# A change to a kernel

A Trainium2 kernel in raw Bass. Each change is traced through the code before it is run; then its result is given, and at the end why.

## The inputs

From the reference program:

~~~python
kernel_name = 'mk_adj_resnorm_d2_adj_r2_a765ba'
_drawn_inputs = setup_inputs
def setup_inputs(seed: int=0):
    np.random.seed(seed)
    _w = jnp.asarray
    def _rec_inputs():
        import jax
        import jax.numpy as jnp
        _gk = jax.random.key(seed)
        x = -0.0005207 + 1.001 * jax.random.normal(jax.random.fold_in(_gk, 1), (2048, 256), jnp.float32)
        _w = (1.0 + jnp.arange(2048, dtype=jnp.float32)) ** (-0.5)
        _w = _w / _w.mean()
        _pij = jnp.clip(0.00195312 * _w[:, None] * _w[None, :], 0.0, 1.0)
        _a = jax.random.uniform(jax.random.fold_in(_gk, 2), (2048, 2048)) < _pij
        adj = _a.astype(jnp.int32)
        return (x, adj)
    x, adj = _rec_inputs()
    def _L0_gnn_setup():
        import jax, jax.numpy as jnp
        import numpy as np
        HEAD_SIZE = 8
        QK_DIM = 256
        V_DIM = 256
        N = 2048
        ATT_DIM = QK_DIM // HEAD_SIZE
        SCALE = ATT_DIM ** (-0.5)
        NEG_FILL = jnp.float32(-9000000000000000.0)
        key = jax.random.key(seed)
        k1, k2, k3, k4 = jax.random.split(key, 4)
        x1 = jax.random.normal(k1, (N, QK_DIM), dtype=jnp.float32)
        x2 = jax.random.normal(k2, (N, QK_DIM), dtype=jnp.float32)
        v = jax.random.normal(k3, (N, V_DIM), dtype=jnp.float32)
        adj = jax.random.randint(k4, (N, N), 0, 2, dtype=jnp.int32)
        return {'x1': x1, 'x2': x2, 'v': v, 'adj': adj}
    _L0_gnn_all = _L0_gnn_setup()
    _L0_gnn_in = {k: v for k, v in _L0_gnn_all.items() if k in ('x2', 'v')}
    del _L0_gnn_all
    def _L1_gnn_setup():
        import jax, jax.numpy as jnp
        import numpy as np
        B, IN_F, OUT_F, H = (1024, 256, 256, 8)
        D = OUT_F // H
        key = jax.random.key(seed)
        ks = jax.random.split(key, 4)
        x = jax.random.normal(ks[0], (B, IN_F), dtype=jnp.float32)
        W_w = jax.random.normal(ks[1], (OUT_F, IN_F), dtype=jnp.float32) * (1.0 / np.sqrt(IN_F))
        W_b = jnp.zeros((OUT_F,), dtype=jnp.float32)
        a = jax.random.normal(ks[2], (2 * D, 1), dtype=jnp.float32) * 0.1
        adj = jax.random.randint(ks[3], (B, B), 0, 2, dtype=jnp.int32)
        return {'x': x, 'adj': adj, 'W_w': W_w, 'W_b': W_b, 'a': a}
    _L1_gnn_all = _L1_gnn_setup()
    _L1_gnn_in = {k: v for k, v in _L1_gnn_all.items() if k in ('W_w', 'W_b', 'a')}
    del _L1_gnn_all
    return {'x': x, 'adj': adj, 'L0_gnn_x2': _L0_gnn_in['x2'], 'L0_gnn_v': _L0_gnn_in['v'], 'L1_gnn_W_w': _L1_gnn_in['W_w'], 'L1_gnn_W_b': _L1_gnn_in['W_b'], 'L1_gnn_a': _L1_gnn_in['a']}
def setup_inputs(seed=0):
    import zlib
    import numpy as np
    out = dict(_drawn_inputs(seed))
    spreads = {'L1_gnn_W_b': (0.0, 0.1)}
    factors = {}
    for name, (base, spread) in spreads.items():
        noise = np.random.default_rng([zlib.crc32(name.encode()), seed]).standard_normal(out[name].shape)
        drawn = base * np.exp(spread * noise) if base else spread * noise
        out[name] = jnp.asarray(drawn.astype(out[name].dtype))
    for name, factor in factors.items():
        out[name] = (out[name] * factor).astype(out[name].dtype)
    return out
~~~

## The kernel

This version passes the check below. Parts that the changes do not touch are left out, as marked.

~~~python
from contextlib import ExitStack
import concourse.bass as bass
from concourse import mybir
F32 = mybir.dt.float32
BF16 = mybir.dt.bfloat16
I32 = mybir.dt.int32
I16 = mybir.dt.int16
ALU = mybir.AluOpType
ACT = mybir.ActivationFunctionType
AX_X = mybir.AxisListType.X
ts = bass.ts
P = 128
H = 8
SLOPE = 0.2
EPS = 1e-5
NEG0 = 9000000000000000.0
NEG1 = 1000000000.0
STEPS = (1 + 3 * H + 5, 1 + 5 * H + 8)
ELU_AT = 1 + 5 * H + 1
BIG = 2.0 ** 100
TINY = 1e-30
TOP = 8
RUN = 16
RING = (24, 44)
TURNED = 24
WEIGHTED = (3, 10)
PLACES_AHEAD = 64
CHUNKS = (16, 8, 6, 5, 5, 4, 4, 4, 4, 4, 3, 3, 3, 3, 3, 3)
SEGS = (16,) + (8,) * 2 + (4,) * 7 + (2,) * 6
BIG_TILE = 0
GROUPS = ((1,), (0,), (10, 11, 12, 13), (6, 7, 8, 9), (4, 5), (2, 3), (14, 15))
KEEP = (24, 0, 16, 16, 24, 24, 16)
BIG_GROUP = 1
REACH = (32, 128, 32, 32, 32, 32, 32)
RUN_ON = 10
LAND_ON = 4
TURN_ON = 7
AHEAD = 1.5
FORESIGHT = 0.1
V_FIRST = 15
LATER = {"rows": 20.0, ("weigh", 0): 20.0, ("sums", 0): 2.0, ("fill", 0): 2.0, "flags": -20.0, "evac": 5.0, ("diagonal", 0): 5.0,
# ... lines 42 to 44 left out
    def __init__(self, eng, sem, base=0):
        self.eng, self.sem, self.base, self.n = eng, sem, base, 0
    def did(self, ins):
        ins.then_inc(self.sem, 1)
        self.n += 1
    def wait(self, but=0):
        if self.base + self.n - but > 0:
            self.eng.wait_ge(self.sem, self.base + self.n - but)
# ... lines 53 to 108 left out
    def reporting(self, b):
        return b + self.reports[b:].index(True)
    def reports_by(self, b):
        return sum(self.reports[:self.reporting(b) + 1])
    def weighed_into(self, b):
        n0 = self.batch0[1, 0]
        return b % WEIGHTED[0] if b < n0 else (b - n0) % WEIGHTED[1]
    def place_before(self, b):
        return max([i for i in range(b) if self.weighed_into(i) == self.weighed_into(b)], default=None)
    def behind(self, q, by=RUN_ON):
        return sum(self.q0[g] + self.C[g] + by <= q for g in range(len(GROUPS)))
    def pieces_by(self, g):
        return sum(len(self.pieces[i]) for i in range(g + 1))
    def group_of_k(self, k):
        return [g for g in range(len(GROUPS)) if self.k0[g] <= k][-1]
    def group_of_q(self, q):
        return [g for g in range(len(GROUPS)) if self.q0[g] <= q][-1]
    def tile_in_group(self, g, c):
        return [i for i, t in enumerate(GROUPS[g]) if self.c_first[t] <= c][-1]
    def found_by(self, q):
        g = self.group_of_q(q)
        if g == BIG_GROUP:
            return g + (q - self.q0[g]) // 4 + 1
        return g + 1 + (3 if g > BIG_GROUP else 0)
    def ended_in(self, layer, g, i):
        c0, m = self.batches[layer, g][i]
        return [self.k0[g] + j for j, t in enumerate(GROUPS[g]) if c0 < self.c_first[t] + CHUNKS[t] <= c0 + m]
class Order:
    def __init__(self):
        self.stages, self.last = {}, {}
    def put(self, engine, time, rank, stage, *after, lag=0.08, holds=None, frees=None):
        after = {a for a in after if a}
        rank += LATER.get(stage[:2], LATER.get(stage[0], 0.0))
        if stage[0] in self.last:
            after.add(self.last[stage[0]])
        self.last[stage[0]] = stage
        self.stages[stage] = (engine, time, rank, after, lag, holds, frees)
    def chains(self, followers):
        open_ends = {stage: len(followers.get(stage, [])) for stage in self.stages}
        done = [stage for stage, n in open_ends.items() if n == 0]
        chain = {}
        for stage in done:
            engine, time, _, after, lag, _, _ = self.stages[stage]
            chain[stage] = time + max((chain[f] + (0.0 if self.stages[f][0] == engine else lag) for f in followers.get(stage, [])), default=0.0)
            for a in after:
                open_ends[a] -= 1
                if open_ends[a] == 0:
                    done.append(a)
        return chain
    def flat(self):
        followers, missing, ready = {}, {}, {}
        for stage, (_, _, _, after, _, _, _) in self.stages.items():
# ... lines 161 to 172 left out
        def earliest(stage):
            holds = self.stages[stage][5]
            return max(ready[stage], free[holds]) if holds else ready[stage]
# ... lines 176 to 195 left out
def all_stages(plan):
    NG, NK, NQ = len(GROUPS), len(plan.order), plan.n_chunks
    o = Order()
    put = o.put
    parts_of = [4 if SEGS[t] > 4 else 2 for t in plan.order]
    where = [(layer, g, i) for layer in range(2) for g in range(NG) for i in range(len(plan.batches[layer, g]))]
    def last_rows(k):
        return ("rows", k, parts_of[k] - 1, parts_of[k])
    def piece(i):
        return [p for g in range(NG) for p in plan.pieces[g] if p[1] == i][0]
    def listed(q):
        g = plan.group_of_q(q)
        return ("find_big", (q - plan.q0[g]) // 4 * 4 + 3) if g == BIG_GROUP else ("find", g)
    def turned(layer, q):
        if layer:
            return ("choose", q)
        return [("copy_edges", a, m) for g in range(NG) for a, m in plan.quads[g] if a <= q < a + m][0]
    def last_pens(name, g):
        return (name, g, len(plan.pen_turns[g]) - 1)
    def scored(b):
        _, g, i = where[b]
        return ("score", 0, g, i // 2 * 2)
    def last_sums(layer, k):
        return ("sums",) + [w for w in where if w[0] == layer and k in plan.ended_in(*w)][0]
    def list_stages(g):
        n, k0, rank = len(GROUPS[g]), plan.k0[g], g - AHEAD
        for k in range(k0, k0 + n):
            big = plan.order[k] == BIG_TILE
            put("SP", 0.5, rank, ("load", k), ("sign", k - 2) if k >= 2 else None, lag=5.0)
            put("ACT", 2.5, rank - 0.2, ("sign", k), ("load", k), last_rows(k - 2) if k >= 2 else None)
            for p in range(parts_of[k]):
                time = (3.0 if big else 0.66 if parts_of[k] == 4 else 1.25) + (2.5 if big else (0.8 if KEEP[g] == 16 else 1.2) if p == parts_of[k] - 1 else 0.0)
                kept_free = g and not big and p == parts_of[k] - 1
                put("DVE", time, rank, ("rows", k, p, parts_of[k]), ("sign", k), ("pack", g - 1) if kept_free else None, ("check", g - 1 - (g - 1 == BIG_GROUP)) if kept_free else None)
        put("ACT", 0.4, rank - 0.2, ("count", g), ("sign", k0 + n - 1))
        put("POOL", 0.25, rank, ("filled", g), ("sign", k0 + n - 1))
# ... lines 232 to 250 left out
    def gather_stages(layer, g):
        for q in range(plan.q0[g], plan.q0[g] + plan.C[g]):
            after = [("weigh",) + where[plan.batch_of[layer, q - RING[layer]]]] if q >= RING[layer] else []
            if layer == 0:
                after += [listed(q), ("mean_v", 3) if q >= V_FIRST else None]
            else:
                after += [("store", NK - 1), ("weigh",) + where[len(where) // 2 - 1], ("back", 1, plan.behind(q) - 1) if plan.behind(q) else None,
                          ("turn", 1, plan.behind(q, TURN_ON) - 1) if plan.behind(q, TURN_ON) else None]
            put("POOL", 1.25, 100 * layer + g, ("gather", layer, q), *after, lag=2.0 if layer else 3.1)
    def edge_stages(layer, g):
        n, rank = layer * NG + g, 100 * layer + g
        early = rank - (1.3 if layer else 0.3)
        b0, nb = plan.batch0[layer, g], len(plan.batches[layer, g])
        last = ("weigh",) + where[b0 + nb - 1]
# ... lines 265 to 299 left out
    def tile_stages(layer, k, rank):
        end = last_sums(layer, k)
        if layer == 0:
# ... lines 303 to 308 left out
            put("ACT", 0.65, rank - 0.3, ("copy_norm", k), ("turn_norm", k), ("project", k - 2) if k >= 2 else None, frees=bank)
            put("PE", 1.5 if k < 8 else 1.95, rank - 0.2, ("project", k), ("copy_norm", k), None if bank is None else ("evac", k - 1) if k else ("copy_big", CHUNKS[BIG_TILE] - 1))
            put("ACT", 0.45, rank - 0.3, ("evac", k), ("project", k), ("store", k - 2) if k >= 2 else None)
            put("SP", 0.5, rank - 2, ("store", k), ("evac", k), lag=2.2)
            g = plan.group_of_k(k)
            if k == plan.k0[g] + len(GROUPS[g]) - 1:
                put("POOL", 0.7, rank - 0.3, ("spread", g), ("evac", k))
        else:
            put("DVE", 0.7, rank - 0.2, ("norm_a", k), end, ("emit", k - 4) if k >= 4 else ("normed", NK - 4 + k))
            put("ACT", 0.9, rank - 0.3, ("elu", k), ("norm_a", k), ("norm_b", k - 2) if k >= 2 else None)
            put("DVE", 0.95, rank - 0.2, ("norm_b", k), ("elu", k))
            put("ACT", 1.0, rank - 0.3, ("spread_of_b", k), ("norm_b", k))
            if k % 2:
                put("ACT", 0.5, rank - 0.3, ("guess", k // 2), ("spread_of_b", k))
                put("DVE", 0.8, rank - 0.3, ("refine", k // 2), ("guess", k // 2))
            put("ACT", 0.6, rank - 0.3, ("emit", k), ("refine", k // 2), ("out", k - 2) if k >= 2 else None)
            put("SP", 0.5, rank - 2, ("out", k), ("emit", k), lag=2.2)
    put("SP", 0.0, 0.0, ("v",), lag=18.0)
    put("SP", 9.5, 0.5, ("w",), ("load", 4), lag=4.0)
    put("PE", 2.2, 0.0, ("sum_w",), ("w",), ("copy_mean", 0))
    put("ACT", 0.7, 0.0, ("copy_w",), ("sum_w",))
    put("POOL", 5.8, 0.0, ("split_b",), ("copy_w",))
    for g in range(NG):
        put("SP", 0.5 if g > 1 else 0.0, g - 1.0 if g > 1 else 0.0, ("x", g), ("load", max(plan.k0[g] + len(GROUPS[g]) - 1, 5)) if g > 1 else None, lag=5.0 if g > 1 else (10.0, 12.0)[g])
    for j in range(4):
        put("PE", 2.5 if j < 3 else 1.6, 0.0, ("mean_v", j), ("v",))
    put("ACT", 0.45, 0.0, ("copy_mean", 0), ("mean_v", 3))
    for g in range(NG):
        list_stages(g)
        gather_stages(0, g)
        edge_stages(0, g)
    for k in range(NK):
        tile_stages(0, k, plan.group_of_k(k))
    for g in range(NG):
        put("PE", 0.035 * plan.C[g] + 0.15, g + 2, ("turn_src", g), ("spread", g), holds="pt")
        put("DVE", 0.025 * plan.C[g] + 0.1, -50, ("add_src", g), ("turn_src", g), frees="pt")
    put("DVE", 0.25, 90, ("column_sums",), ("copy_norm", NK - 1))
# ... lines 346 to 358 left out
def ends_layer(k):
    return k >= len(CHUNKS) - len(GROUPS[-1])
def bank_of(n):
    return 1 if n >= len(GROUPS) - 1 and (n - len(GROUPS) + 1) % 2 == 0 else 0
def bank_before(plan, n):
    same = [i for i in range(n) if bank_of(i) == bank_of(n)]
    return plan.batch0[divmod(same[-1] + 1, len(GROUPS))] if same else 0
def general_pass(nc, block, x, xT, adj, kT, v, wT, w_b, a, out, sdT_dram, needed, out_stored, seen):
    N, C = x.shape
    D = C // H
    NT = N // P
    NB = N // 512
    SCALE = float(D) ** -0.5
    with ExitStack() as ctx:
        def sb(name, shape, dt=F32):
            return ctx.enter_context(nc.sbuf_tensor(name, shape, dt))
        def psum(name, shape):
            return ctx.enter_context(nc.psum_tensor(name, shape, F32))
        def sem(name):
            return ctx.enter_context(nc.semaphore(name))
# ... lines 379 to 415 left out
        S = [{n: sem(f"{n}{layer}") for n in names} for layer in range(2)]
# ... lines 417 to 427 left out
        def _(sp):
            for stored in out_stored:
                sp.wait_ge(stored, 16 * (NT // 2))
            with sp.If(seen["sp"] > 0):
# ... lines 432 to 434 left out
                sp.dma_start(wT_sb[:], wT.rearrange("(k p) c -> p k c", p=P)).then_inc(loaded, 16)
                sp.dma_start(bias_row[:], w_b.rearrange("(a c) -> a c", a=1)).then_inc(loaded, 16)
                sp.dma_start(a_b[:], a.rearrange("k b -> b k").to_broadcast([P, 2 * D])).then_inc(loaded, 16)
                sp.wait_ge(sd_copied, NT)
                sp.wait_ge(norm_ready, 1)
                sp.dma_start(sdT_dram, sdT[:]).then_inc(sd_stored, 16)
                sp.wait_ge(sd_stored, 16)
                sp.dma_start(big[:], sdT_dram.rearrange("(a h) n -> a h n", a=1).to_broadcast([P, H, N])).then_inc(layer1_loaded, 16)
                sp.wait_ge(norm_ready, 2)
                sp.dma_start(out.rearrange("(t p) c -> p t c", p=P), res[:]).then_inc(out_done, 16)
# ... lines 445 to 466 left out
        def _(pe):
            with pe.If(pe.value_load(needed, min_val=0, max_val=1) > 0):
# ... lines 469 to 472 left out
                for layer in range(2):
# ... lines 474 to 476 left out
                    if layer == 1:
                        pe.wait_ge(norm_ready, 1)
                        for t in range(NT):
# ... lines 480 to 487 left out
                            for k in range(2):
                                nc.tensor.matmul(ps_m[:, 0:C], xt_sb[:, k, :], wT_sb[:, k, :], start=(k == 0), stop=False)
                            nc.tensor.matmul(ps_m[:, 0:C], ones_row[:], bias_row[:], start=False, stop=True).then_inc(h_ready, 1)
                        for t in range(NT):
                            pe.wait_ge(hstep, 4 * (t + 1))
# ... lines 493 to 560 left out
        def _(dve):
            with dve.If(seen["dve"] > 0):
# ... lines 563 to 565 left out
                for layer in range(2):
# ... lines 567 to 569 left out
                    if layer == 1:
                        hs = Steps(dve, hstep)
                        for t in range(NT):
                            dve.wait_ge(h_copied, t + 1)
                            for k, dst in ((0, ssrc), (1, sdst)):
                                hs.wait()
                                hs.did(nc.vector.tensor_tensor(att[:].rearrange("p (h d) -> p h d", d=D), val[:, t, :].rearrange("p (h d) -> p h d", d=D),
                                                               a_b[:, k * D:(k + 1) * D].unsqueeze(1).to_broadcast([P, H, D]), ALU.mult))
                                hs.wait()
                                hs.did(nc.vector.tensor_reduce(dst[:, t, :], att[:].rearrange("p (h d) -> p h d", d=D), AX_X, ALU.add))
                    with dve.Fori(0, NT) as t:
# ... lines 581 to 586 left out
                        for h in range(H):
# ... lines 588 to 600 left out
                            st.wait()
                            nc.vector.tensor_reduce(nmax[:], score[:], AX_X, ALU.max, negate=True).then_inc(s["max_ready"], 1)
                            dve.wait_ge(s["probs_ready"], n + 2)
                            st.did(nc.vector.reciprocal(rinv[:], rsum[:]))
# ... lines 605 to 640 left out
def edge_pass(nc, block, x, adj, kv, w_nat, wT, w_b, a, out, table, needed, out_stored):
    seen = {}
    N, C = x.shape
    D = C // H
    NT = N // P
    D1 = D + 1
    CV = H * D1
    CG = CV + H
    CX = CG + H
    SCALE = float(D) ** -0.5
    plan = Plan()
    NG = len(GROUPS)
    MAXG = max(len(g) for g in GROUPS)
    MAXK = max(KEEP)
    M0 = TOP * SEGS[BIG_TILE] * 2
    with ExitStack() as ctx:
        def sb(name, shape, dt=F32):
            return ctx.enter_context(nc.sbuf_tensor(name, shape, dt))
        def psum(name, shape):
            return ctx.enter_context(nc.psum_tensor(name, shape, F32))
        def sem(name):
            return ctx.enter_context(nc.semaphore(name))
        ident = sb("e_ident", [P, P])
        identb = sb("e_identb", [P, P], BF16)
        row_no = sb("e_row_no", [P, P])
        mean_w = sb("e_mean_w", [P, P])
        below = sb("e_below", [P, P])
        edge_at = sb("e_edge_at", [P, 16])
        place_no = sb("e_place_no", [P, MAXK])
        tile_base = sb("e_tile_base", [P, NT])
        caps = sb("e_caps", [P, NT])
        part_no = sb("e_part_no", [P, 1])
        first_rows = sb("e_first_rows", [P, 1], I32)
        a_diag = sb("e_a_diag", [P, 2, 2 * H])
        w_sb = sb("e_w_sb", [P, 2, C])
        w_flat = w_sb[0:3].rearrange("p k c -> p (k c)")
        b_less = w_flat[:, 0:CX]
        b_parts = w_flat[:, CX:CX + CX // 2].bitcast(BF16)
        onesb = w_flat[:, CX + CX // 2:CX + CX // 2 + P // 2].bitcast(BF16)
        less = w_flat[:, 2 * C - 2:2 * C]
        w_ext = sb("e_w_ext", [P, 2, CX])
        b_row = sb("e_b_row", [3, CX])
        b_col = sb("e_b_col", [P, 2])
        xres = sb("e_xres", [P, NT, C])
        left = sb("e_left", [P, 2, 2, MAXG, C])
        diagonal = sb("e_diagonal", [P, 3, P])
        mean_row = sb("e_mean_row", [P, CV])
        x_sums = sb("e_x_sums", [P, 2, NT])
        x_sum = sb("e_x_sum", [P, 2])
        hx = sb("e_hx", [P, 2, CG])
        src_parts = sb("e_src_parts", [P, 3, NT, H])
        search = sb("e_search", [P, PLACES_AHEAD, P])
# ... lines 693 to 735 left out
        pens = sb("e_pens", [P, plan.pens_width], BF16)
        ring = sb("e_ring", [P, RING[0], C + CV])
        ring_flat = ring[:].rearrange("p r c -> p (r c)")
        rings = [ring, ring_flat[:, 0:RING[1] * CG].rearrange("p (r c) -> p r c", c=CG)]
        v_all = ring_flat[:, RING[0] * (C + CV) - NT * CV:]
        prod = sb("e_prod", [P, 2, 2 * C])
        score = sb("e_score", [P, 2, 18, H])
# ... lines 743 to 745 left out
        weight_t = sb("e_weight_t", [P, P])
        weighted_0 = sb("e_weighted", [P, WEIGHTED[0], 2 * CV])
        left_flat = left[:].rearrange("p a b k c -> p (a b k c)")
        weighted = [weighted_0[:, i, :] for i in range(WEIGHTED[0])] + [left_flat[:, C + i * 2 * CV:C + (i + 1) * 2 * CV] for i in range(WEIGHTED[1] - WEIGHTED[0])]
        rden = sb("e_rden", [P, H])
        y = sb("e_y", [P, 4, C])
# ... lines 752 to 775 left out
        S = {}
        def s(name):
            if name not in S:
                S[name] = sem("e_" + name)
            return S[name]
# ... lines 781 to 794 left out
        def turn_bank_free(eng, stage):
            at_least(eng, "turns_copied", turns_before[stage])
            at_least(eng, "src_added", src_turns_before[stage])
        def edges_turned(q):
            return [turns_before[st] for st in turns_before if st[0] == "turn_edges" and st[1] <= q < st[1] + st[2]][0]
        def pens_turned(g):
            return turns_before["turn_pens", g, len(plan.pen_turns[g]) - 1]
        def sel(q):
            return sel_rows[:, q * P:(q + 1) * P]
        def landing(layer, q):
            return ring_loaded[q % RING[0] if layer == 0 else q % RING[1] // 2]
        def arrived(eng, layer, q):
            if layer == 0:
                eng.wait_ge(landing(0, q), 16 * (q // RING[0] + 1))
            else:
                before = len([i for i in range(plan.n_chunks) if i % RING[0] == q % RING[1] // 2])
                eng.wait_ge(landing(1, q), 16 * before + 32 * (q // RING[1] + 1))
        def at_least(eng, name, n):
            if n > 0:
                eng.wait_ge(s(name), n)
        def lens(g):
            return len(GROUPS[g]), plan.k0[g], plan.q0[g], plan.C[g]
        def pens_at(g, i):
            at = plan.pens_at[g][i]
            return at, at + P + (2 - i) * REACH[g]
        def width(g):
            return 3 if g == BIG_GROUP else KEEP[g] + 3
        def selection(layer, q, m):
            if layer and q < PLACES_AHEAD:
                return search[:, q:q + m, :]
            at = q - PLACES_AHEAD if layer else q % TURNED
            return sel_edges[:, at:at + m, :]
        def codes_in(ap):
            return ap.bitcast(I16).rearrange("p (n e) -> p n e", e=2)[:, :, 0]
        def upper(ap):
            return ap.bitcast(BF16).rearrange("p k (c e) -> p k c e", e=2)[:, :, :, 1]
        def norm_bank(k):
            return pq[1] if k == NT - 1 else pt
        def row_bank(k):
            return pq[0] if k == NT - 1 else pj
        def by_head(ap):
            return ap.rearrange("p (h d) -> p h d", d=D)
        @block.sync
        def _(sp):
            def load_adj(k):
                t = plan.order[k]
                if k >= 2:
                    sp.wait_ge(s("sgn_ready"), k - 1)
                sp.dma_start(adj_tile[:, k % 2, :], adj[t * P:(t + 1) * P, :]).then_inc(adj_loaded[k % 2], 16)
            def load_x(g):
                n, k0, _, _ = lens(g)
                t0 = GROUPS[g][0]
                sp.dma_start(xres[:, k0:k0 + n, :], x[t0 * P:(t0 + n) * P, :].rearrange("(t p) c -> p t c", p=P)).then_inc(x_loaded[g], 16)
            load_adj(0)
            load_adj(1)
            load_x(1)
            sp.dma_start(v_all.rearrange("p (t c) -> p t c", c=CV), kv[:, C:C + CV].rearrange("(t p) c -> p t c", p=P)).then_inc(s("v_loaded"), 16)
            load_adj(2)
            load_adj(3)
            for stage in stages:
                if stage[0] == "load" and stage[1] >= 4:
                    load_adj(stage[1])
                elif stage[0] == "w":
                    sp.wait_ge(s("cleared"), 4)
                    sp.dma_start(w_sb[:], w_nat.rearrange("(k p) c -> p k c", p=P)).then_inc(s("w_loaded"), 16)
                    for o in range(2):
                        sp.dma_start(b_col[:, o:o + 1], w_b[o * P:(o + 1) * P].rearrange("(p a) -> p a", a=1)).then_inc(s("w_loaded"), 16)
                    for k in range(2):
                        sp.dma_start(w_ext[:, k, 0:CV].rearrange("p (h e) -> p h e", e=D1)[:, :, 0:D], wT[k * P:(k + 1) * P, :].rearrange("p (h d) -> p h d", d=D)).then_inc(s("w_loaded"), 16)
                    for p in range(3):
                        sp.dma_start(b_row[p:p + 1, 0:CV].rearrange("p (h e) -> p h e", e=D1)[:, :, 0:D], w_b.rearrange("(a h d) -> a h d", a=1, d=D)).then_inc(s("w_loaded"), 16)
                    for h in range(H):
                        rows = slice(h % 4 * D, h % 4 * D + D)
                        sp.dma_start(a_diag[rows, h // 4, h:h + 1], a[D:2 * D, :]).then_inc(s("w_loaded"), 16)
                        sp.dma_start(a_diag[rows, h // 4, H + h:H + h + 1], a[0:D, :]).then_inc(s("w_loaded"), 16)
                elif stage[0] == "x" and stage[1] >= 2:
                    load_x(stage[1])
                elif stage[0] == "store":
                    k = stage[1]
                    t = plan.order[k]
                    sp.wait_ge(s("row_ready"), k + 1)
                    sp.dma_start(table[t * P:(t + 1) * P, :], hx[:, k % 2, :]).then_inc(table_stored[k % 2], 16)
                elif stage[0] == "out":
                    k = stage[1]
                    t = plan.order[k]
                    if k == NT - 1:
                        seen["sp"] = sp.value_load(needed, min_val=0, max_val=1)
                    sp.wait_ge(s("emitted"), k + 1)
                    sp.dma_start(out[t * P:(t + 1) * P, :], y_out[:, k % 2, :]).then_inc(out_stored[k % 2], 16)
        @block.gpsimd
        def _(pool):
            own = Steps(pool, s("pool_step"))
            nc.gpsimd.iota(val_codes[:, 0, :], pattern=[[1, N]], base=1, channel_multiplier=0, allow_small_or_imprecise_dtypes=True).then_inc(s("const_ready"), 1)
            own.did(nc.gpsimd.iota(first_rows[:], pattern=[[0, 1]], base=P * plan.order[0], channel_multiplier=1))
            own.did(nc.gpsimd.memset(ident[:], 0.0))
            own.did(nc.gpsimd.memset(ones[:], 1.0))
            own.wait()
            nc.gpsimd.affine_select(out=below[:], in_=ones[:], compare_op=ALU.is_gt, fill=0.0, base=0,
                                    pattern=[[1, P]], channel_multiplier=-1).then_inc(s("const_ready"), 1)
            nc.gpsimd.affine_select(out=ident[:], in_=ident[:], compare_op=ALU.not_equal, fill=1.0, base=0,
                                    pattern=[[-1, P]], channel_multiplier=1).then_inc(s("const_ready"), 1)
            nc.gpsimd.iota(edge_at[:], pattern=[[P, 16]], base=0, channel_multiplier=1, allow_small_or_imprecise_dtypes=True).then_inc(s("const_ready"), 1)
            nc.gpsimd.iota(place_no[:], pattern=[[1, MAXK]], base=0, channel_multiplier=0, allow_small_or_imprecise_dtypes=True).then_inc(s("const_ready"), 1)
            nc.gpsimd.iota(row_no[:], pattern=[[1, P]], base=1, channel_multiplier=0, allow_small_or_imprecise_dtypes=True).then_inc(s("const_ready"), 1)
            nc.gpsimd.iota(sign_row[:, :, 1], pattern=[[0, NT]], base=1, channel_multiplier=1, allow_small_or_imprecise_dtypes=True).then_inc(s("const_ready"), 1)
            nc.gpsimd.iota(part_no[:], pattern=[[0, 1]], base=0, channel_multiplier=1, allow_small_or_imprecise_dtypes=True).then_inc(s("const_ready"), 1)
            for k, t in enumerate(plan.order):
                nc.gpsimd.memset(tile_base[:, k:k + 1], float(P * plan.c_first[t])).then_inc(s("const_ready"), 1)
            nc.gpsimd.indirect_dma_start(out=xres[:, 0, :], out_offset=None, in_=x, in_offset=bass.IndirectOffsetOnAxis(ap=first_rows[:], axis=0)).then_inc(x_loaded[0], 16)
            pool.wait_ge(s("const_ready"), 3)
            nc.gpsimd.tensor_copy(identb[:], ident[:]).then_inc(s("const_ready"), 1)
            nc.gpsimd.memset(kth[:], 0.0).then_inc(s("const_ready"), 1)
            nc.gpsimd.memset(mean_w[:], 1.0 / N).then_inc(s("const_ready"), 1)
            own.did(nc.gpsimd.memset(flags[:], 0.0))
            nc.gpsimd.memset(a_diag[:], 0.0).then_inc(s("cleared"), 1)
            nc.gpsimd.memset(w_ext[:, :, 0:CV], 0.0).then_inc(s("cleared"), 1)
            nc.gpsimd.memset(b_row[:, 0:CV], 0.0).then_inc(s("cleared"), 1)
            pool.wait_ge(s("cleared"), 3)
            nc.gpsimd.memset(b_row[:, 0:CV].rearrange("p (h e) -> p h e", e=D1)[:, :, D:D1], 1.0).then_inc(s("cleared"), 1)
            nc.gpsimd.memset(eps[:], EPS).then_inc(s("const_ready"), 1)
            nc.gpsimd.memset(minus_half[:], -0.5).then_inc(s("const_ready"), 1)
            for k, t in enumerate(plan.order):
                nc.gpsimd.memset(caps[:, k:k + 1], float(P * CHUNKS[t]) + 0.75).then_inc(s("const_ready"), 1)
            for stage in stages:
                if stage[0] == "gather":
                    _, layer, q = stage
                    if q >= RING[layer]:
                        pool.wait_ge(s("weighted_ready"), plan.batch_of[layer, q - RING[layer]] + 1)
                    if layer == 0:
                        pool.wait_ge(s("found"), plan.found_by(q))
                        if q >= V_FIRST:
                            pool.wait_ge(s("mean_summed"), 1)
                    elif q == 0:
# ... lines 928 to 950 left out
                elif stage[0] == "shift":
                    k = stage[1]
                    one = slice(k % 4, k % 4 + 1)
                    pool.wait_ge(s("var_ready"), k + 1)
                    at_least(pool, "normed", k - 3)
# ... lines 956 to 963 left out
                elif stage[0] == "split_b":
# ... lines 965 to 968 left out
                    for j in range(2):
                        own.did(nc.gpsimd.tensor_copy(b_parts, b_row[:]))
                        own.wait()
                        own.did(nc.gpsimd.tensor_scalar(b_less, b_parts, less[:, j:j + 1], None, ALU.mult))
                        own.wait()
                        own.did(nc.gpsimd.tensor_tensor(b_row[:], b_row[:], b_less, ALU.add))
                        own.wait()
                    nc.gpsimd.tensor_copy(b_parts, b_row[:]).then_inc(s("bias_split"), 1)
                elif stage[0] == "filled":
                    g = stage[1]
# ... lines 979 to 981 left out
                elif stage[0] == "flags":
# ... lines 983 to 988 left out
                    own.wait()
                    rels = rel[:, g % 2, 0:C_g].unsqueeze(2).to_broadcast([P, C_g, H])
                    ends = rel_end[:, g % 2, 0:C_g].unsqueeze(2).to_broadcast([P, C_g, H])
                    to = [flags[:, g % 2, i, H:(C_g + 1) * H].rearrange("p (c h) -> p c h", h=H) for i in range(2)]
                    own.did(nc.gpsimd.tensor_scalar(to[0], rels, 0.0, -BIG, ALU.is_equal, ALU.mult))
# ... lines 994 to 1018 left out
        def _(act):
            own = Steps(act, s("act_step"))
            nc.scalar.preload_act_table_set("natural_log_exp_and_others")
            for stage in stages:
# ... lines 1023 to 1027 left out
                elif stage[0] == "count":
                    g = stage[1]
                    n, k0, _, _ = lens(g)
                    ks = slice(k0, k0 + n)
                    act.wait_ge(s("sgn_ready"), k0 + n)
                    own.did(nc.scalar.activation(half[:, ks], signs[:, ks], ACT.Copy, bias=-0.25, scale=0.5))
                    nc.scalar.activation(middle[:, ks], signs[:, ks], ACT.Copy, bias=0.5, scale=0.5).then_inc(s("counted"), 1)
                elif stage[0] == "check":
                    g = stage[1]
                    n, k0, _, _ = lens(g)
                    K = KEEP[g]
# ... lines 1039 to 1060 left out
                elif stage[0] == "copy_pens":
                    g, i = stage[1:3]
                    CH = plan.C[g] * H
# ... lines 1064 to 1073 left out
                elif stage[0] == "copy_w":
                    act.wait_ge(s("w_summed"), 1)
                    for k in range(2):
                        nc.scalar.copy(w_ext[:, k, CV:CX], pj[:, k * 2 * H:(k + 1) * 2 * H]).then_inc(s("w_ready"), 1)
                    nc.scalar.copy(b_row[:, CV:CX], pj[0:3, 4 * H:6 * H]).then_inc(s("w_ready"), 1)
                elif stage[0] == "copy_mean":
                    act.wait_ge(s("mean_summed"), stage[1] + 1)
                    at_least(act, "sums_read", stage[1] * NT)
                    nc.scalar.activation(mean_row[:], pj[:, 0:CV], ACT.Copy, scale=(1.0, 1.0 / N)[stage[1]]).then_inc(s("mean_ready"), 1)
                elif stage[0] == "exp":
                    _, layer, g = stage
                    n = layer * NG + g
                    CH = plan.C[g] * H
# ... lines 1087 to 1100 left out
                elif stage[0] == "spread_of_b":
                    k = stage[1]
                    one = slice(k % 4, k % 4 + 1)
                    act.wait_ge(s("z_ready"), NT + k + 1)
                    own.did(nc.scalar.activation(neg_mean[:, one], total[:, one], ACT.Copy, scale=-1.0 / C))
# ... lines 1106 to 1136 left out
                elif stage[0] == "guess":
                    j = stage[1]
                    two = slice(j % 2 * 2, j % 2 * 2 + 2)
                    act.wait_ge(s("const_ready"), N_CONST)
                    own.did(nc.scalar.activation(log_var[:, two], squares[:, two], ACT.Ln, bias=eps[:], scale=1.0 / C))
# ... lines 1142 to 1152 left out
        def _(pe):
            for stage in stages:
                if stage[0] == "prefix":
# ... lines 1156 to 1160 left out
                    if g == BIG_GROUP + 1:
                        pe.wait_ge(s("slots_copied"), CHUNKS[BIG_TILE])
                    nc.tensor.matmul(pl[:, 0:n], below[:], signs[:, k0:k0 + n], start=True, stop=True).then_inc(s("off_summed"), 1)
                elif stage[0] == "move":
                    g = stage[1]
                    n, k0, q0, C_g = lens(g)
                    W = width(g)
# ... lines 1168 to 1170 left out
                    for c in range(C_g):
                        i = plan.tile_in_group(g, c)
                        to = pl[:, c * W:(c + 1) * W]
                        nc.tensor.matmul(to, sel(q0 + c), slot_hi[:, g % 2, i * W:(i + 1) * W], start=True, stop=False)
                        last = nc.tensor.matmul(to, sel(q0 + c), slot_lo[:, g % 2, i * W:(i + 1) * W], start=False, stop=True)
                    last.then_inc(s("list_moved"), 1)
                elif stage[0] == "move_big":
# ... lines 1178 to 1185 left out
                    bank = place_banks[c % 2]
                    nc.tensor.matmul(bank[:, 0:M0], sel(q), rank0[:], start=True, stop=True)
                    nc.tensor.matmul(bank[:, M0:2 * M0], sel(q), hi0[:], start=True, stop=False)
                    nc.tensor.matmul(bank[:, M0:2 * M0], sel(q), lo0[:], start=False, stop=True).then_inc(s("slots_moved"), 1)
                elif stage[0] == "turn_pens":
                    g, i = stage[1:3]
                    CH, X = plan.C[g] * H, REACH[g]
# ... lines 1193 to 1196 left out
                    for which in plan.pen_turns[g][i]:
                        some = flags[:, g % 2, which, :]
                        if which == 0:
                            nc.tensor.matmul(pt[0:CH, at:at + X], some[:, 0:CH], identb[:, P - X:P], start=True, stop=True)
                            at += X
                        nc.tensor.matmul(pt[0:CH, at:at + P], some[:, H:H + CH], identb[:], start=True, stop=True)
                        last = nc.tensor.matmul(pt[0:CH, at + P:at + P + X], some[:, 2 * H:2 * H + CH], identb[:, 0:X], start=True, stop=True)
                        at += P + X
                    last.then_inc(s("edges_turned"), 1)
                elif stage[0] == "turn_edges":
                    _, q, m = stage
                    pe.wait_ge(s("const_ready"), N_CONST)
                    turn_bank_free(pe, stage)
                    for j in range(m):
                        last = nc.tensor.matmul(pt[:, j * P:(j + 1) * P], sel(q + j), identb[:], start=True, stop=True)
                    last.then_inc(s("edges_turned"), 1)
                elif stage[0] == "sum_w":
                    pe.wait_ge(s("mean_ready"), 1)
                    pe.wait_ge(s("w_loaded"), 16 * (8 + 2 * H))
                    for k in range(2):
                        for o in range(2):
                            nc.tensor.matmul(pj[:, k * 2 * H:(k + 1) * 2 * H], w_sb[:, o, k * P:(k + 1) * P], a_diag[:, o, :], start=(o == 0), stop=(o == 1))
                    for o in range(2):
                        last = nc.tensor.matmul(pj[0:3, 4 * H:6 * H], b_col[:, o:o + 1].to_broadcast([P, 3]), a_diag[:, o, :], start=(o == 0), stop=(o == 1))
                    last.then_inc(s("w_summed"), 1)
                elif stage[0] == "mean_v":
                    j = stage[1]
                    if j == 0:
                        pe.wait_ge(s("const_ready"), N_CONST)
                        pe.wait_ge(s("v_loaded"), 16)
                    for t in range(j * NT // 4, (j + 1) * NT // 4):
                        last = nc.tensor.matmul(pj[:, 0:CV], mean_w[:], v_all[:, t * CV:(t + 1) * CV], start=(t == 0), stop=(t == NT - 1))
                    if j == 3:
                        last.then_inc(s("mean_summed"), 1)
                elif stage[0] == "mean_h":
                    pe.wait_ge(s("h_ready"), NT)
                    pe.wait_ge(s("columns_summed"), 1)
                    nc.tensor.matmul(pj[:, 0:CV], manyb, b_parts[:, 0:CV], start=True, stop=False)
                    for j in range(2):
                        last = nc.tensor.matmul(pj[:, 0:CV], x_sum[:, j:j + 1].to_broadcast([P, P]), w_ext[:, j, 0:CV], start=False, stop=(j == 1))
                    last.then_inc(s("mean_summed"), 1)
                elif stage[0] == "queries":
# ... lines 1239 to 1251 left out
                elif stage[0] == "turn_src":
# ... lines 1253 to 1256 left out
                    for c in range(C_g):
                        k = k0 + plan.tile_in_group(g, c)
                        last = nc.tensor.matmul(pt[:, c * 3 * H:(c + 1) * 3 * H], sel(q0 + c), upper(src_parts[:, :, k, :]), start=True, stop=True)
                    last.then_inc(s("src_turned"), 1)
                elif stage[0] == "turn":
                    _, layer, g = stage
                    n = layer * NG + g
                    CH = plan.C[g] * H
# ... lines 1265 to 1271 left out
                elif stage[0] == "back":
                    _, layer, g = stage
                    n = layer * NG + g
                    CH = plan.C[g] * H
                    pe.wait_ge(s("exp_ready"), n + 1)
                    nc.tensor.transpose(softmax[bank_of(n)][:, 0:CH], weight_t[0:CH, :], ident[0:CH, 0:CH]).then_inc(s("weight_turned"), 1)
                elif stage[0] == "fill":
# ... lines 1279 to 1282 left out
                    at_least(pe, "sums_read", n - 1)
                    nc.tensor.matmul(po[n % 2][:, 0:CV], diagonal[:, n % 3, :], mean_row[:], start=True, stop=False)
                elif stage[0] == "sums":
                    _, layer, g, i = stage
# ... lines 1287 to 1289 left out
                    for j in range(m):
# ... lines 1291 to 1300 left out
                        else:
                            pe.wait_ge(s("chosen"), q + 1)
                        last = nc.tensor.matmul(po[n % 2][:, 0:CV], selection(layer, q, 1)[:, 0, :], weighted[plan.weighed_into(b)][:, j * CV:(j + 1) * CV], start=False, stop=final)
                    if plan.reports[b]:
                        last.then_inc(s("sums_done"), 1)
# ... lines 1306 to 1315 left out
                elif stage[0] == "project":
# ... lines 1317 to 1321 left out
                    if k == 0:
                        pe.wait_ge(s("bias_split"), 1)
                        pe.wait_ge(s("slots_copied"), CHUNKS[BIG_TILE])
                    nc.tensor.matmul(row_bank(k)[:, 0:CX], onesb, b_parts, start=True, stop=False)
                    for j in range(2):
                        last = nc.tensor.matmul(row_bank(k)[:, 0:CX], xts[k % 2][:, j * P:(j + 1) * P], w_ext[:, j, :], start=False, stop=(j == 1))
                    last.then_inc(s("h_summed"), 1)
                elif stage[0] == "bad_sum":
                    pe.wait_ge(s("bad_ready"), 1)
                    pe.wait_ge(s("mean_ready"), 2)
                    nc.tensor.matmul(pj[:, 0:5 * NT], mean_w[:], bad[:].rearrange("p a t -> p (a t)"), start=True, stop=True).then_inc(s("bad_summed"), 1)
        @block.vector
        def _(dve):
            v = nc.vector
            st = Steps(dve, s("dve_step"))
            def with_x(k):
                return v.scalar_tensor_tensor(out=y[:, k % 4, :], in0=y[:, k % 4, :], scalar=1.0, in1=xres[:, k, :],
                                              op0=ALU.mult, op1=ALU.add, accum_out=total[:, k % 4:k % 4 + 1])
            def divide(n, k):
                t = plan.order[k]
                dve.wait_ge(s("sums_done"), plan.reports_by(plan.batch_of[n // NT, plan.first[t] + CHUNKS[t] - 1]))
                sums = po[n % 2][:, 0:CV].rearrange("p (h d) -> p h d", d=D1)
                st.did(v.reciprocal(rden[:], sums[:, :, D]))
                st.wait()
                v.tensor_tensor(by_head(y[:, k % 4, :]), sums[:, :, 0:D], rden[:].unsqueeze(2).to_broadcast([P, H, D]), ALU.mult).then_inc(s("sums_read"), 1)
                dve.wait_ge(s("sums_read"), n + 1)
            st.did(v.memset(score[:], 0.0))
            dve.wait_ge(s("const_ready"), 1)
            st.did(v.tensor_copy(val_codes[:, 1, :], val_codes[:, 0, :]))
            for stage in stages:
# ... lines 1352 to 1416 left out
                elif stage[0] == "place":
                    g = stage[1]
                    n, k0, _, _ = lens(g)
                    K, W = width(g) - 3, width(g)
# ... lines 1421 to 1435 left out
                elif stage[0] == "pack":
                    g = stage[1]
                    n, k0, _, _ = lens(g)
                    K, W = width(g) - 3, width(g)
# ... lines 1440 to 1450 left out
                elif stage[0] == "find":
# ... lines 1452 to 1464 left out
                    else:
                        K, W = KEEP[g], width(g)
# ... lines 1467 to 1491 left out
                elif stage[0] == "score":
# ... lines 1493 to 1520 left out
                    else:
# ... lines 1522 to 1525 left out
                        while c < C_g:
                            at = (q0 + c) % RING[1]
                            m = min(C_g - c, RING[1] - at)
                            st.did(v.tensor_tensor(score[:, n % 2, 1 + c:1 + c + m, :], src[:, q0 + c:q0 + c + m, :], rings[1][:, at:at + m, CV:CG], ALU.add))
                            c += m
                        st.wait()
                        sc = score[:, n % 2, 1:1 + C_g, :]
                        v.scalar_tensor_tensor(out=sc, in0=sc, scalar=SLOPE, in1=sc, op0=ALU.mult, op1=ALU.max).then_inc(s("scores_ready"), 1)
                elif stage[0] == "scan":
                    _, layer, g = stage
                    n = layer * NG + g
                    CH, X = plan.C[g] * H, REACH[g]
# ... lines 1538 to 1567 left out
                elif stage[0] == "weigh":
# ... lines 1569 to 1577 left out
                    if had is not None:
                        dve.wait_ge(s("sums_done"), plan.reports_by(had))
                    v.tensor_tensor(weighted[plan.weighed_into(b)][:, 0:m * CV].rearrange("p (c h d) -> p c h d", c=m, d=D1), rings[layer][:, at:at + m, lo:lo + CV].rearrange("p c (h d) -> p c h d", d=D1),
                                    softmax[bank_of(n)][:, c0 * H:(c0 + m) * H].rearrange("p (c h) -> p c h", h=H).unsqueeze(3).to_broadcast([P, m, H, D1]), ALU.mult).then_inc(s("weighted_ready"), 1)
                elif stage[0] == "norm":
                    k = stage[1]
# ... lines 1584 to 1587 left out
                elif stage[0] == "normed" and ends_layer(stage[1]):
                    k = stage[1]
                    one = slice(k % 4, k % 4 + 1)
                    dve.wait_ge(s("normed"), k)
                    dve.wait_ge(s("shift_ready"), k + 1)
# ... lines 1593 to 1605 left out
                elif stage[0] == "refine":
                    j = stage[1]
                    two = slice(j % 2 * 2, j % 2 * 2 + 2)
                    if j == NT // 2 - 1:
                        seen["dve"] = dve.value_load(needed, min_val=0, max_val=1)
# ... lines 1611 to 1615 left out
                    st.did(v.scalar_tensor_tensor(out=rstd[:, two], in0=guessed[:, two], scalar=1.5, in1=guess[:, two], op0=ALU.add, op1=ALU.mult))
                    st.wait()
                    v.tensor_tensor(shift[:, two], neg_mean[:, two], rstd[:, two], ALU.mult).then_inc(s("refined"), 1)
                    dve.wait_ge(s("refined"), j + 1)
                elif stage[0] == "column_sums":
                    dve.wait_ge(s("turns_copied"), turns_before["turn_norm", NT - 1] + 1)
                    dve.wait_ge(s("slots_moved"), CHUNKS[BIG_TILE])
                    st.did(v.memset(manyb, float(N)))
                    v.tensor_reduce(x_sum[:], x_sums[:], AX_X, ALU.add).then_inc(s("columns_summed"), 1)
                    st.wait()
                elif stage[0] == "needed":
                    dve.wait_ge(s("bad_summed"), 1)
                    st.did(v.tensor_reduce(bad_sum[:], pj[0:1, 0:5 * NT], AX_X, ALU.add))
                    st.wait()
                    st.did(v.tensor_scalar(needed, bad_sum[:], 0.0, None, ALU.is_gt))
                    st.wait()
    return seen
N_BELOW = 2
N_LIST = 26
N_CONST = 45
def resnorm_gnn(nc, x, xT, adj, kv, kT, v, w_nat, wT, w_b, a, out, table, sdT_dram):
    with nc.sbuf_tensor("needed", [1, 1], I32) as needed:
        with nc.semaphore("out_stored_even") as even, nc.semaphore("out_stored_odd") as odd:
            with nc.Block() as block:
                seen = edge_pass(nc, block, x, adj, kv, w_nat, wT, w_b, a, out, table, needed[:], [even, odd])
                general_pass(nc, block, x, xT, adj, kT, v, wT, w_b, a, out, sdT_dram, needed[:], [even, odd], seen)
def kernel(x, adj, L0_gnn_x2, L0_gnn_v, L1_gnn_W_w, L1_gnn_W_b, L1_gnn_a):
    import numpy as np
    import concourse.bacc as bacc
    from concourse.bass_utils import run_bass_kernel_spmd
    nc = bacc.Bacc("TRN2", target_bir_lowering=False, num_devices=1)
    x, x2, v, w = (np.asarray(t) for t in (x, L0_gnn_x2, L0_gnn_v, L1_gnn_W_w))
    by_head = v.reshape(v.shape[0], H, -1)
    kv = np.concatenate([x2, np.concatenate([by_head, np.ones_like(by_head[:, :, :1])], axis=2).reshape(v.shape[0], -1)], axis=1)
    laid_out = {
        "x": x, "xT": x.T, "adj": adj, "kv": kv, "kT": x2.T, "v": v,
        "w_nat": w, "wT": w.T, "w_b": L1_gnn_W_b, "a": L1_gnn_a,
    }
    arrays, args = {}, []
    for name, arr in laid_out.items():
        arr = np.ascontiguousarray(arr)
        arrays[f"in_{name}"] = arr
        args.append(nc.dram_tensor(f"in_{name}", arr.shape, mybir.dt.from_np(arr.dtype), kind="ExternalInput").ap())
    N, C = x.shape
    args.append(nc.dram_tensor("out_0", x.shape, F32, kind="ExternalOutput").ap())
    args.append(nc.dram_tensor("table", (N, C + 2 * H), F32, kind="Internal").ap())
    args.append(nc.dram_tensor("sdT_dram", (H, N), F32, kind="Internal").ap())
# ... lines 1663 to 1665 left out
~~~

## The check

Each version is built for the chip and then run in the instruction-level simulator with its race detector on. The run must end, and the outputs must be finite and agree with the reference within bounds. A version can fail by a data race, a semaphore race, a deadlock, NaN or inf, wrong values, a read of memory that it has not written, or a refusal by the build. The simulator fills memory that was never written with NaN and refuses most reads of bytes that still belong to an earlier tile. The race detector takes semaphore waits and drains, with what follows from them, as order. Queue order serves between TensorE's matmuls and transposes, except in the row-tile case below; on another engine it does not order a compute instruction's write after an earlier compute instruction's read, whatever the distance. It also counts as data races, when nothing orders them, two engines on one PSUM bank and 32-partition quadrant, reads included; two matmuls from different row tiles of one tiling mode into one bank and quadrant; and two Pool instructions in which different Q7 cores both read or both write the same 16 partitions, the cores being counted from each operand's start partition. A wait on an engine's compute instruction covers its earlier compute instructions. Most reads of SBUF or PSUM bytes last written under another tensor's name are refused, padding included.

## Change 1, to the kernel above

~~~diff
--- before.py
+++ after.py
@@ -324,7 +324,7 @@
             put("ACT", 0.6, rank - 0.3, ("emit", k), ("refine", k // 2), ("out", k - 2) if k >= 2 else None)
             put("SP", 0.5, rank - 2, ("out", k), ("emit", k), lag=2.2)
     put("SP", 0.0, 0.0, ("v",), lag=18.0)
-    put("SP", 9.5, 0.5, ("w",), ("load", 4), lag=4.0)
+    put("SP", 6.0, 0.5, ("w",), lag=14.0)
     put("PE", 2.2, 0.0, ("sum_w",), ("w",), ("copy_mean", 0))
     put("ACT", 0.7, 0.0, ("copy_w",), ("sum_w",))
     put("POOL", 5.8, 0.0, ("split_b",), ("copy_w",))
@@ -671,7 +671,9 @@
         caps = sb("e_caps", [P, NT])
         part_no = sb("e_part_no", [P, 1])
         first_rows = sb("e_first_rows", [P, 1], I32)
-        a_diag = sb("e_a_diag", [P, 2, 2 * H])
+        a_spread = sb("e_a_diag", [P, 2 * DIAG_STEP])
+        a_diag = a_spread[:, 0:4 * H].rearrange("p (o c) -> p o c", o=2)
+        a_places = a_spread[:].rearrange("p (o x) -> p o x", x=DIAG_STEP)
         w_sb = sb("e_w_sb", [P, 2, C])
         w_flat = w_sb[0:3].rearrange("p k c -> p (k c)")
         b_less = w_flat[:, 0:CX]
@@ -857,16 +859,13 @@
                 elif stage[0] == "w":
                     sp.wait_ge(s("cleared"), 4)
                     sp.dma_start(w_sb[:], w_nat.rearrange("(k p) c -> p k c", p=P)).then_inc(s("w_loaded"), 16)
-                    for o in range(2):
-                        sp.dma_start(b_col[:, o:o + 1], w_b[o * P:(o + 1) * P].rearrange("(p a) -> p a", a=1)).then_inc(s("w_loaded"), 16)
+                    sp.dma_start(b_col[:].unsqueeze(2), w_b.rearrange("(o p a) -> p o a", p=P, a=1)).then_inc(s("w_loaded"), 16)
                     for k in range(2):
                         sp.dma_start(w_ext[:, k, 0:CV].rearrange("p (h e) -> p h e", e=D1)[:, :, 0:D], wT[k * P:(k + 1) * P, :].rearrange("p (h d) -> p h d", d=D)).then_inc(s("w_loaded"), 16)
-                    for p in range(3):
-                        sp.dma_start(b_row[p:p + 1, 0:CV].rearrange("p (h e) -> p h e", e=D1)[:, :, 0:D], w_b.rearrange("(a h d) -> a h d", a=1, d=D)).then_inc(s("w_loaded"), 16)
-                    for h in range(H):
-                        rows = slice(h % 4 * D, h % 4 * D + D)
-                        sp.dma_start(a_diag[rows, h // 4, h:h + 1], a[D:2 * D, :]).then_inc(s("w_loaded"), 16)
-                        sp.dma_start(a_diag[rows, h // 4, H + h:H + h + 1], a[0:D, :]).then_inc(s("w_loaded"), 16)
+                    sp.dma_start(b_row[:, 0:CV].rearrange("p (h e) -> p h e", e=D1)[:, :, 0:D], w_b.rearrange("(a h d) -> a h d", a=1, d=D).to_broadcast([3, H, D])).then_inc(s("w_loaded"), 16)
+                    for i in range(4):
+                        for j in range(2):
+                            sp.dma_start(a_places[i * D:(i + 1) * D, :, j * H + i:j * H + i + 1], a[(1 - j) * D:(2 - j) * D, :].unsqueeze(1).to_broadcast([D, 2, 1])).then_inc(s("w_loaded"), 16)
                 elif stage[0] == "x" and stage[1] >= 2:
                     load_x(stage[1])
                 elif stage[0] == "store":
@@ -906,7 +905,7 @@
             nc.gpsimd.memset(kth[:], 0.0).then_inc(s("const_ready"), 1)
             nc.gpsimd.memset(mean_w[:], 1.0 / N).then_inc(s("const_ready"), 1)
             own.did(nc.gpsimd.memset(flags[:], 0.0))
-            nc.gpsimd.memset(a_diag[:], 0.0).then_inc(s("cleared"), 1)
+            nc.gpsimd.memset(a_spread[:], 0.0).then_inc(s("cleared"), 1)
             nc.gpsimd.memset(w_ext[:, :, 0:CV], 0.0).then_inc(s("cleared"), 1)
             nc.gpsimd.memset(b_row[:, 0:CV], 0.0).then_inc(s("cleared"), 1)
             pool.wait_ge(s("cleared"), 3)
@@ -1212,7 +1211,7 @@
                     last.then_inc(s("edges_turned"), 1)
                 elif stage[0] == "sum_w":
                     pe.wait_ge(s("mean_ready"), 1)
-                    pe.wait_ge(s("w_loaded"), 16 * (8 + 2 * H))
+                    pe.wait_ge(s("w_loaded"), 16 * N_W)
                     for k in range(2):
                         for o in range(2):
                             nc.tensor.matmul(pj[:, k * 2 * H:(k + 1) * 2 * H], w_sb[:, o, k * P:(k + 1) * P], a_diag[:, o, :], start=(o == 0), stop=(o == 1))
@@ -1631,6 +1630,8 @@
                     st.wait()
     return seen
 N_BELOW = 2
+N_W = 13
+DIAG_STEP = 20
 N_LIST = 26
 N_CONST = 45
 def resnorm_gnn(nc, x, xT, adj, kv, kT, v, w_nat, wT, w_b, a, out, table, sdT_dram):
~~~

### Trace

1. The hunks, in order.
- `put("SP", 6.0, 0.5, ("w",), lag=14.0)`: the `w` stage loses its predecessor `("load", 4)`, and its time and lag change.
- Buffers: `e_a_diag` becomes `[P, 40]`, with views `a_diag` (first 32 columns as 2 x 16) and `a_places` (2 x 20).
- `w` stage: `b_col` goes from 2 DMAs to 1, `b_row` from 3 to 1, `a_diag` from 16 to 8. All increment `w_loaded`.
- Pool memset: now `a_spread[:]`.
- `sum_w`: waits for `16 * N_W`.
- Constants: `N_W = 13`, `DIAG_STEP = 20`.

2. Can the reordered `w` stage deadlock? The SP branch begins with `sp.wait_ge(s("cleared"), 4)`. The four increments come from Pool memsets of `a_spread`, `w_ext`, `b_row` and the `D:D1` columns of `b_row`, all before Pool's stage loop. Pool's waits before them are its own steps, `const_ready >= 3` and `cleared >= 3`. The printed increments that meet these are Pool's own: the first iota and two affine_selects for 3, and three memsets for 3. None needs an SP load. Even if `w` is the first stage in SP's loop, ahead of `load 4`, SP is therefore released. `load_adj(0)` to `load_adj(3)`, `load_x(1)` and the `v_all` load are issued before the loop. `load_adj(2)` and `load_adj(3)` wait for `sgn_ready` 1 and 2, which come from ACT work on tiles already loaded. No cycle arises. The middle of `flat` is left out, but `("v",)` already has an empty `after`, so a stage without a predecessor is a form that it handles.

3. Does moving `w` earlier expose a buffer? Its destinations are `w_sb`, `b_col`, `w_ext`, `b_row` and `a_spread`. `w_sb` is later overlaid by `b_less`, `b_parts`, `onesb` and `less`. The overlay writes printed in `split_b` follow `copy_w` in the stage graph, and `copy_w` follows `sum_w`. `copy_w` has `act.wait_ge(s("w_summed"), 1)`, and the last `sum_w` matmul increments that. `split_b`'s opening wait is left out and the diff does not alter it. Nothing printed uses these bytes before `w` except the memsets, and `cleared >= 4` orders those.

4. PSUM bank `pj`: `mean_v` accumulates there, `copy_mean 0` reads it on ACT, and `sum_w` overwrites it. `pe.wait_ge(s("mean_ready"), 1)` still stands, and `("copy_mean", 0)` is still a predecessor. Could the big tile's moves also use `pj`? `place_banks` and the waits of `move_big` are left out. `project` at k=0 waits for `slots_copied`, while `sum_w` has no such wait. Removing a delay in front of `w` does not add a reason for `sum_w` to fall later. No fault follows from printed lines, though this corner cannot be closed completely.

5. `a_diag` addresses. The old writes for head h were rows `(h % 4) * 32` onward, at flat column `16 * (h // 4) + h` for the upper half of `a`, and 8 more for the lower half. With h = 4o + i the column is 16o + 4o + i = 20o + i. The new write is `a_places[i*D:(i+1)*D, :, j*H+i]`, flat column 20o + 8j + i.
- i=0, j=0: rows 0 to 31, columns 0 and 20. Old h=0 gave 0, and h=4 gave 16+4 = 20. Equal.
- i=2, j=1: rows 64 to 95, columns 10 and 30. Old h=2 gave 8+2 = 10, and h=6 gave 16+14 = 30. Equal.
- i=3, j=1: rows 96 to 127, columns 11 and 31. Old h=7 gave 16+15 = 31. Equal, and inside the 32 columns of `a_diag`.

Source: j=0 takes `a[32:64]`, matching the old `a[D:2*D]` at column h. j=1 takes `a[0:32]`, matching the old `H + h`. Both heads of one row block receive the same 32 values, so the broadcast over o is right.

6. Do the eight DMAs overlap? Different i use disjoint partitions. For one i, j=0 writes columns i and 20+i, and j=1 writes 8+i and 28+i. The spans interleave but no byte is shared. Each DMA names each destination element once. The repeat of step 0 is in the source only, which the Trainium skill permits in its DMA page.

7. Shapes and partition rule. The destination slice is [32, 2, 1]. The source `a[...]` is [32, 1], unsqueezed to [32, 1, 1] and broadcast to [32, 2, 1]. The destination's o step is 20 elements inside a row of 40, so partitions come from dim 0 alone. Start partitions 0, 32, 64 and 96 are used by a DMA, in fp32 elements aligned to 4 bytes.

8. `b_col`: `w_b` has 256 entries. `"(o p a) -> p o a"` with p=128 and a=1 gives o=2 and shape [128, 2, 1], with element (p, o) at 128o + p. The old `b_col[:, o]` took `w_b[o*P:(o+1)*P]`, the same values. `b_col[:].unsqueeze(2)` is also [128, 2, 1].

9. `b_row`: the tensor is `[3, CX]`. The first CV = 8 * 33 = 264 columns viewed by head and cut to D give [3, 8, 32]. The source is [1, 8, 32] broadcast to 3 on the leading dim, the same construction as the `sdT_dram` load in `general_pass`. The ones at columns `D:D1` are not touched by the DMA. Each row receives what its separate DMA gave.

10. Semaphore total: `w_sb` 1, `b_col` 1, `w_ext` 2, `b_row` 1, diagonal 4 * 2 = 8, together 13, so 208. The old total was 1+2+2+3+16 = 24, equal to `8 + 2 * H`. `sum_w` waits for exactly 208, so every DMA must have completed in full. A partial mixture cannot meet that wait. The printed code has no other wait on `w_loaded`.

11. Reads: `a_diag[:, o, :]` is 16 contiguous columns, 0 to 15 or 16 to 31. All 40 columns are zeroed under the one tensor name `e_a_diag` before the DMAs, so the zeros between heads exist. Columns 32 to 39 are written and never read. The matmul shapes [128,128] by [128,16] are unchanged. Zeroing 40 contiguous fp32 columns is an ordinary Pool operand in SBUF.

12. Names and room: `N_W` and `DIAG_STEP` are module globals, defined before `kernel` is called. `e_a_diag` grows by 32 bytes per partition. The total cannot be formed from the printed declarations.

13. Weighing: addresses, values, shapes and the count all agree. The riskiest new access is the strided pair of columns through `a_places`. The identity 16o + 4o + i = 20o + i closes its values, and `pe.wait_ge(s("w_loaded"), 16 * N_W)` closes its order. The remaining doubt is the regenerated stage order, whose deciding lines are partly left out. The forecast is that the version passes.

Verdict before the run: it passes the check (chance of passing: 88 in 100).

### Result

The version was refused by the build.

~~~text
ValueError: Your last dimension for in_w_b ap.ap=[[1, 128], [128, 2]] isn't contiguous! This results in O(n) DMAs for 1 element each. Fix or silence with `dma_start(..., allow_slow_non_contiguous=True)` or `with nc.allow_non_contiguous_dma(reason=...)`, which add [1, 1] padding
  line 1664, in kernel: resnorm_gnn(nc, *args)
  line 1641, in resnorm_gnn: seen = edge_pass(nc, block, x, adj, kv, w_nat, wT, w_b, a, out, table, needed[:], [even, odd])
  line 839, in edge_pass: @block.sync
  line 862, in _: sp.dma_start(b_col[:].unsqueeze(2), w_b.rearrange("(o p a) -> p o a", p=P, a=1)).then_inc(s("w_loaded"), 16)
~~~

## Why change 1 failed

Another version passed the same check. Against the failing version:

~~~diff
--- before.py
+++ after.py
@@ -859,13 +859,13 @@
                 elif stage[0] == "w":
                     sp.wait_ge(s("cleared"), 4)
                     sp.dma_start(w_sb[:], w_nat.rearrange("(k p) c -> p k c", p=P)).then_inc(s("w_loaded"), 16)
-                    sp.dma_start(b_col[:].unsqueeze(2), w_b.rearrange("(o p a) -> p o a", p=P, a=1)).then_inc(s("w_loaded"), 16)
+                    sp.dma_start(b_col[:].unsqueeze(2), w_b.rearrange("(o p a) -> p o a", p=P, a=1), allow_slow_non_contiguous=True).then_inc(s("w_loaded"), 16)
                     for k in range(2):
                         sp.dma_start(w_ext[:, k, 0:CV].rearrange("p (h e) -> p h e", e=D1)[:, :, 0:D], wT[k * P:(k + 1) * P, :].rearrange("p (h d) -> p h d", d=D)).then_inc(s("w_loaded"), 16)
                     sp.dma_start(b_row[:, 0:CV].rearrange("p (h e) -> p h e", e=D1)[:, :, 0:D], w_b.rearrange("(a h d) -> a h d", a=1, d=D).to_broadcast([3, H, D])).then_inc(s("w_loaded"), 16)
                     for i in range(4):
                         for j in range(2):
-                            sp.dma_start(a_places[i * D:(i + 1) * D, :, j * H + i:j * H + i + 1], a[(1 - j) * D:(2 - j) * D, :].unsqueeze(1).to_broadcast([D, 2, 1])).then_inc(s("w_loaded"), 16)
+                            sp.dma_start(a_places[i * D:(i + 1) * D, :, j * H + i:j * H + i + 1], a[(1 - j) * D:(2 - j) * D, :].unsqueeze(1).to_broadcast([D, 2, 1]), allow_slow_non_contiguous=True).then_inc(s("w_loaded"), 16)
                 elif stage[0] == "x" and stage[1] >= 2:
                     load_x(stage[1])
                 elif stage[0] == "store":
~~~

The build stops at `sp.dma_start(b_col[:].unsqueeze(2), w_b.rearrange("(o p a) -> p o a", p=P, a=1))`. With `p=P` and `a=1`, the 256 entries of `w_b` become shape [128, 2, 1]: partition step 1, count 128; `o` step 128, count 2; `a` count 1. The message prints `[[1, 128], [128, 2]]`, so the size-1 dimension no longer counts. The last dimension left steps 128 elements, and the builder refuses it as not contiguous, one element per transfer. The rule comes from the message; the Trainium skill's DMA page gives only the cost, that a non-contiguous last dim lowers to one descriptor per element.

The old code issued one DMA per `o`, `w_b[o * P:(o + 1) * P].rearrange("(p a) -> p a", a=1)`. Each left a single run of step 1, so merging the two created the step of 128.

Hunk 1 of the repair adds `allow_slow_non_contiguous=True` to this DMA and to the eight `a_places` DMAs. The rearranges and slices stay the same: the flag silences the check and, by the message, adds [1, 1] padding, and the element-wise transfer remains. The `a_places` DMAs end in a size-1 dimension too, in front of which stands a step of 20 on the destination and a broadcast on the source. They were likely to be refused next, but the build stopped before them.

On a chip. The build refuses this version, so no program exists and nothing reaches a chip.

The trace in hindsight. Step 8 went wrong. It worked out "shape [128, 2, 1], with element (p, o) at 128o + p" and closed on equal values. That formula already holds the step of 128 between the two elements of a partition. It was assumed that the trailing dimension of size 1 counts as a contiguous last dimension; nothing tested whether it survives into the access pattern. Dropping it from the printed rearrange leaves [1, 128], [128, 2], the very pattern in the message, while the removed per-`o` DMAs leave one run of step 1. The skill's DMA page warns of a strided last dim.

Step 7 has the same gap: it checked partitions and alignment of `a_places[...]` but not what is innermost once the size-1 dimension goes, a step of 20. Step 13 then named that access as the riskiest for its values and order, without the builder's contiguity check.

The recount of `w_loaded` holds: 1 + 1 + 2 + 1 + 8 = 13, and the old 1 + 2 + 2 + 3 + 16 = 24. The column identity 20o + i and step 9 stand as well.

To carry over. When several DMAs are merged into one with an added dimension, drop the size-1 dimensions from both access patterns and read the step of the last one left. If it is greater than 1, expect this builder, in raw Bass, to refuse the DMA unless `allow_slow_non_contiguous=True` is given or, by the message, it stands in `with nc.allow_non_contiguous_dma(reason=...)`.
